# A change to a kernel

A Trainium2 kernel in Tile for eight cores. Each change is traced through the code before it is run; then its result is given, and at the end why.

## The inputs

From the reference program:

~~~python
kernel_name = 'mk_rec_standalone_d1_rec_r8_928428'
~~~

The reference program's inputs, by name, type and shape, before any split over the cores:

~~~text
r_strength: bfloat16 [512, 4, 4]
r_x: bfloat16 [512, 256]
L0_rec_er_W1: bfloat16 [256, 256]
L0_rec_er_b1: bfloat16 [256]
L0_rec_er_g1: bfloat16 [256]
L0_rec_er_be1: bfloat16 [256]
L0_rec_er_W2: bfloat16 [2048, 256]
L0_rec_er_b2: bfloat16 [2048]
L0_rec_ei_W1: bfloat16 [256, 256]
L0_rec_ei_b1: bfloat16 [256]
L0_rec_ei_g1: bfloat16 [256]
L0_rec_ei_be1: bfloat16 [256]
L0_rec_ei_W2: bfloat16 [2048, 256]
L0_rec_ei_b2: bfloat16 [2048]
L0_rec_Wq_r: bfloat16 [512, 512]
L0_rec_bq_r: bfloat16 [512]
L0_rec_Wq_i: bfloat16 [512, 512]
L0_rec_bq_i: bfloat16 [512]
L0_rec_Wk_r: bfloat16 [512, 512]
L0_rec_bk_r: bfloat16 [512]
L0_rec_Wk_i: bfloat16 [512, 512]
L0_rec_bk_i: bfloat16 [512]
L0_rec_Wv_r: bfloat16 [512, 512]
L0_rec_bv_r: bfloat16 [512]
L0_rec_Wv_i: bfloat16 [512, 512]
L0_rec_bv_i: bfloat16 [512]
L0_rec_Wo_r: bfloat16 [512, 512]
L0_rec_bo_r: bfloat16 [512]
L0_rec_Wo_i: bfloat16 [512, 512]
L0_rec_bo_i: bfloat16 [512]
L0_rec_int_Wr: bfloat16 [4, 512, 512]
L0_rec_int_Wi: bfloat16 [4, 512, 512]
L0_rec_meas_Mr: bfloat16 [512, 512]
L0_rec_meas_Mi: bfloat16 [512, 512]
L0_rec_post_W: bfloat16 [512, 512]
L0_rec_post_b: bfloat16 [512]
L0_rec_post_g: bfloat16 [512]
L0_rec_post_be: bfloat16 [512]
~~~

## The kernel

This version passes the check below.

~~~python
import numpy as np
import ml_dtypes
from concourse import mybir
AF = mybir.ActivationFunctionType
OP = mybir.AluOpType
AX = mybir.AxisListType
ET = mybir.EngineType
BF = mybir.dt.bfloat16
F32 = mybir.dt.float32
ALL = ("core_a", "core_b", "hbm")
P = "L0_rec_"
TINY = 2.0 ** -60
LNEXP = "natural_log_exp_and_others"
def input_shard_spec():
    return {"r_x": (ALL, None), "r_strength": (ALL, None, None)}
def _ap(t):
    return t[tuple(slice(None) for _ in t.shape)]
def _consts():
    c = np.zeros((128, 432), np.float32)
    p = np.arange(128)
    c[p, p] = 1.0
    for m in range(64):
        c[m + 64, 128 + m] = 1.0
        c[m, 128 + 64 + m] = -1.0
    c[p, 256 + p % 32] = 1.0
    c[p, 288 + p % 8] = 1.0
    c[p, 296 + p % 64] = 1.0
    c[p, 360 + p % 64] = -1.0
    c[:, 424:432] = np.where(p[:, None] % 8 == np.arange(8)[None], 0.0, -1e30)
    return c.astype(ml_dtypes.bfloat16)
def kernel(tc, ins, outs):
    with tc.manual_schedule(engines={ET.PE, ET.Activation, ET.DVE, ET.SP, ET.Pool}):
        _body(tc, ins, outs)
SEGS = ((0, 2, 256), (1, 4, 128), (3, 8, 64), (7, 8, 64))
QS = ((0, 0, 128, slice(0, 256, 2)), (0, 128, 128, slice(256, 512, 2)), (1, 0, 128, slice(1, 512, 4)),
      (2, 0, 64, slice(3, 512, 8)), (3, 0, 64, slice(7, 512, 8)))
def _body(tc, ins, outs):
    nc = tc.nc
    I = lambda n: _ap(ins[P + n])
    cdram = nc.inline_tensor(_consts(), "kconsts")
    with tc.sbuf_pool(name="w", bufs=1) as wp, tc.sbuf_pool(name="k", bufs=1) as kp, \
            tc.psum_pool(name="ps", bufs=8) as pp:
        def bank(dt=F32, n=512):
            return pp.tile([128, n], dt, name="bank", tag="bank")
        mm = nc.tensor.matmul
        V, A_, G = nc.vector, nc.scalar, nc.gpsimd
        rowt = wp.tile([1, 2, 256], BF, name="rowt")
        one1 = wp.tile([1, 64], BF, name="one1")
        V.memset(one1[:], 1.0)
        browA = wp.tile([128, 128], BF, name="browA")
        V.memset(browA[:], 0.0)
        zero = wp.tile([128, 512], BF, name="zero")
        V.memset(zero[:], 0.0)
        browB = wp.tile([128, 128], BF, name="browB")
        V.memset(browB[:], 0.0)
        cst = wp.tile([128, 432], BF, name="cst")
        ident = cst[:, 0:128]
        perm = cst[:, 128:256]
        msk = cst[:, 288:296]
        d64 = cst[:, 296:360]
        xn = wp.tile([64, 256], BF, name="xn")
        w1n = wp.tile([128, 2, 2, 256], BF, name="w1n")
        a128 = lambda n: I(n).rearrange("(a b) -> a b", b=128)
        a64 = lambda n: I(n).rearrange("(a b) -> a b", b=64)
        w2T = wp.tile([128, 2, 2, 2048], BF, name="w2T")
        w2n = wp.tile([128, 2, 16, 256], BF, name="w2n")
        G.dma_start(out=cst[:], in_=cdram[:, :])
        nc.sync.dma_start(out=xn[:], in_=_ap(ins["r_x"]))
        A_.dma_start(out=w1n[:, 0], in_=I("er_W1").rearrange("(c p) k -> p c k", p=128))
        nc.sync.dma_start(out=w1n[:, 1], in_=I("ei_W1").rearrange("(c p) k -> p c k", p=128))
        for r, t in enumerate(("er", "ei")):
            G.dma_start(out=rowt[:, r], in_=I(t + "_b1").unsqueeze(0))
        for r, t in enumerate(("er", "ei")):
            for g in range(4):
                nc.sync.dma_start(out=w2n[:, r, 4 * g:4 * g + 4],
                                  in_=I(t + "_W2")[512 * g:512 * g + 512].rearrange("(c p) k -> p c k", p=128))
        for r, t in enumerate(("er", "ei")):
            (A_ if r == 0 else G).dma_start(out=browA[2 * r:2 * r + 2, :], in_=a128(t + "_g1"))
            (A_ if r == 0 else G).dma_start(out=browA[4 + 2 * r:6 + 2 * r, :], in_=a128(t + "_be1"))
        for r, t in enumerate(("er", "ei")):
            (A_ if r == 0 else G).dma_start(out=browA[32 + 16 * r:48 + 16 * r, :], in_=a128(t + "_b2"))
        for o, nm in ((0, "bq"), (8, "bk")):
            for r, t in enumerate(("_r", "_i")):
                G.dma_start(out=browB[o:o + 8, 64 * r:64 * r + 64], in_=a64(nm + t))
        for r, t in enumerate(("_r", "_i")):
            G.dma_start(out=browB[16 + 4 * r:20 + 4 * r, :], in_=a128("bv" + t))
        A_.preload_act_table(AF.Gelu)
        st = wp.tile([128, 2, 4], BF, name="st")
        pbt = wp.tile([128, 3, 256], BF, name="pbt")
        pbr = wp.tile([1, 512], BF, name="pbr")
        BD = wp.tile([128, 8, 2, 128], BF, name="BD")
        def late_loads():
            for r, t in enumerate(("_r", "_i")):
                for o, nm in ((32, "bq"), (36, "bk")):
                    G.dma_start(out=browB[o + 2 * r:o + 2 * r + 2, :], in_=a128(nm + t)[0:2])
            for r, t in enumerate(("_r", "_i")):
                G.dma_start(out=browB[24 + 4 * r:28 + 4 * r, :], in_=a128("bo" + t))
            G.memset(BD[:], 0.0)
        def later_loads():
            for i in range(2):
                G.dma_start(out=st[64 * i:64 * i + 64],
                            in_=_ap(ins["r_strength"]).rearrange("b (s i) j -> i b s j", i=2)[i])
            G.dma_start(out=pbr[:], in_=I("post_b").unsqueeze(0))
            for k, t in ((1, "post_g"), (2, "post_be")):
                for o in range(2):
                    G.dma_start(out=pbt[64 * o:64 * o + 64, k],
                                in_=I(t)[256 * o:256 * o + 256].unsqueeze(0).broadcast_to([64, 256]))
        wq = {}
        for nm in ("Wq", "Wk", "Wv", "Wo"):
            wq[nm] = wp.tile([128, 2, 4, 512], BF, name=nm)
            for r, t in enumerate(("_r", "_i")):
                nc.sync.dma_start_transpose(out=wq[nm][:, r], in_=I(nm + t))
        iw = []
        for s, (e0, es, w) in enumerate(SEGS):
            iw.append([wp.tile([128, 4, 4, w], BF, name=f"iw{s}{k}") for k in range(2)])
            for k, t in enumerate(("int_Wr", "int_Wi")):
                nc.sync.dma_start_transpose(out=iw[s][k][:].rearrange("p c n e -> p c (n e)"),
                                            in_=I(t).rearrange("n e k -> (n e) k")[e0::es])
        mw = wp.tile([128, 2, 4, 512], BF, name="mw")
        for r, t in enumerate(("meas_Mr", "meas_Mi")):
            nc.sync.dma_start_transpose(out=mw[:, r], in_=I(t))
        pw = wp.tile([128, 4, 512], BF, name="pw")
        nc.sync.dma_start_transpose(out=pw[:], in_=I("post_W"))
        onec = wp.tile([128, 1], BF, name="onec")
        V.memset(onec[:], 1.0)
        e8 = wp.tile([128, 1], F32, name="e8")
        V.memset(e8[:], 1e-8)
        l8 = wp.tile([128, 1], F32, name="l8")
        V.memset(l8[:], float(np.log(0.125)))
        nh = wp.tile([128, 1], F32, name="nh")
        V.memset(nh[:], -0.5)
        hf = wp.tile([1, 64], F32, name="hf")
        V.memset(hf[:], 0.5)
        tny = wp.tile([128, 1], F32, name="tny")
        V.memset(tny[:], TINY)
        def warm(n, w=512):
            wb = bank()
            for _ in range(n):
                mm(wb[:, 0:w], lhsT=zero[:, 0:128], rhs=zero[:, 0:w], start=True, stop=True)
        def rsqrt_pool(out, in_, eps, sgn=None):
            t = kp.tile([128, 1], F32, name="rsq")
            if sgn is None:
                V.tensor_scalar(t[:], in_, eps, None, OP.add)
            else:
                V.tensor_scalar(t[:], in_, sgn, eps, OP.mult, OP.add)
            G.tensor_tensor(out, t[:], nh[:], OP.pow)
        warm(6)
        tb = bank(BF, 1024)
        for c in range(2):
            nc.tensor.transpose(tb[:, 64 * c:64 * c + 64], xn[:, 128 * c:128 * c + 128], ident[0:64, 0:64])
        xT = wp.tile([128, 2, 64], BF, name="xT")
        V.tensor_copy(xT[:].rearrange("p a b -> p (a b)"), tb[:, 0:128])
        w1T = wp.tile([128, 2, 2, 256], BF, name="w1T")
        for r in range(2):
            tw = bank(BF, 1024)
            for k in range(2):
                for c in range(2):
                    nc.tensor.transpose(tw[:, 256 * k + 128 * c:256 * k + 128 * c + 128],
                                        w1n[:, r, c, 128 * k:128 * k + 128], ident)
            V.tensor_copy(w1T[:, r].rearrange("p a b -> p (a b)"), tw[:, 0:512])
        def w2t(r, g, eng):
            tw = bank(BF, 1024)
            for k in range(2):
                for c in range(4):
                    nc.tensor.transpose(tw[:, 512 * k + 128 * c:512 * k + 128 * c + 128],
                                        w2n[:, r, 4 * g + c, 128 * k:128 * k + 128], ident)
            if eng is None:
                A_.copy(w2T[:, r, 0, 512 * g:512 * g + 512], tw[:, 0:512])
                V.tensor_copy(w2T[:, r, 1, 512 * g:512 * g + 512], tw[:, 512:1024])
            else:
                eng(w2T[:, r, :, 512 * g:512 * g + 512], tw[:].rearrange("p (k m) -> p k m", k=2))
        hp = bank()
        for r in range(2):
            mm(hp[64 * r:64 * r + 64, 0:256], lhsT=one1[:], rhs=rowt[:, r], start=True, stop=False)
        for r in range(2):
            for k in range(2):
                mm(hp[64 * r:64 * r + 64, 0:256], lhsT=xT[:, k, :], rhs=w1T[:, r, k, :], start=False, stop=(k == 1))
        bs = kp.tile([128, 6], F32, name="bs")
        mv = kp.tile([128, 2], F32, name="mv")
        V.bn_stats(bs[:], hp[:, 0:256])
        V.bn_aggr(mv[:], bs[:])
        rst = kp.tile([128, 1], F32, name="rst")
        rsqrt_pool(rst[:], mv[:, 1:2], 1e-5)
        late_loads()
        w2t(0, 0, A_.copy)
        w2t(0, 1, V.tensor_copy)
        bps = bank(BF, 1024)
        nc.tensor.transpose(bps[:, 0:128], browA[:], ident)
        bcA = wp.tile([128, 64], F32, name="bcA")
        xh = wp.tile([128, 256], BF, name="xh")
        V.tensor_scalar(xh[:], hp[:, 0:256], mv[:, 0:1], rst[:], OP.subtract, OP.mult)
        V.tensor_copy(bcA[:], bps[:, 0:64])
        w2t(0, 2, A_.copy)
        w2t(0, 3, V.tensor_copy)
        tp = bank(BF, 1024)
        for c in range(2):
            nc.tensor.transpose(tp[:, 128 * c:128 * c + 128], xh[:, 128 * c:128 * c + 128], ident)
        hT = wp.tile([128, 2, 2, 64], BF, name="hT")
        for r in range(2):
            for c in range(2):
                A_.activation(hT[:, r, c, :], tp[:, 128 * c + 64 * r:128 * c + 64 * r + 64], AF.Gelu,
                              bias=bcA[:, 4 + 2 * r + c:5 + 2 * r + c], scale=bcA[:, 2 * r + c:2 * r + c + 1])
        sT = wp.tile([128, 2, 4, 256], BF, name="sT")
        def sproj(r):
            sps = [bank(), bank()]
            vec = (r,)
            for hb in range(2):
                for cc in range(2):
                    if hb not in vec:
                        a = 32 + 16 * r + 2 * hb + cc
                        sel = ident[:, a:a + 13:4].unsqueeze(1).unsqueeze(3).broadcast_to([128, 8, 4, 8])
                        mm(sps[hb][:, 256 * cc:256 * cc + 256], lhsT=browA[:], rhs=sel, start=(cc == 0), stop=False,
                           skip_group_check=True)
            for n, hb in ((0, 0), (0, 1), (1, 0), (1, 1), (2, 0), (2, 1), (3, 0), (3, 1)):
                for cc in range(2):
                    o = sps[hb][:, 256 * cc:256 * cc + 256].rearrange("p (g n b) -> p n g b", g=8, n=4)[:, n]
                    m0 = n * 512 + (2 * hb + cc) * 128
                    for k in range(2):
                        mm(o, lhsT=w2T[:, r, k, m0:m0 + 128], rhs=hT[:, r, k, :],
                           start=(hb in vec and k == 0 and n == 0 and cc == 0), stop=(k == 1), skip_group_check=True)
                if r == 0 and (n, hb) == (1, 1):
                    w2t(1, 2, V.tensor_copy)
                if n == 3:
                    dst = sT[:, r, 2 * hb:2 * hb + 2, :]
                    if hb in vec:
                        for cc in range(2):
                            a = 32 + 16 * r + 2 * hb + cc
                            V.tensor_tensor(dst[:, cc].rearrange("p (g n b) -> p g n b", g=8, n=4),
                                            sps[hb][:, 256 * cc:256 * cc + 256].rearrange(
                                                "p (g n b) -> p g n b", g=8, n=4),
                                            bcA[:, a:a + 13:4].unsqueeze(1).unsqueeze(3).broadcast_to([128, 8, 4, 8]),
                                            OP.add)
                    else:
                        A_.copy(dst.rearrange("p a b -> p (a b)"), sps[hb][:])
            return sps
        w2t(1, 0, V.tensor_copy)
        w2t(1, 1, A_.copy)
        sproj(0)
        w2t(1, 3, V.tensor_copy)
        sc0, sc1 = sproj(1)
        bpb = bank(BF, 1024)
        nc.tensor.transpose(bpb[:, 0:128], browB[:], ident)
        bcB = wp.tile([128, 40], F32, name="bcB")
        V.tensor_copy(bcB[:], bpb[:, 0:40])
        S = wp.tile([128, 2, 2, 128], BF, name="S")
        def build_s():
            G.tensor_tensor(S[:].rearrange("p a c (j b) -> p (a c j) b", b=64),
                            st[:].rearrange("p a j -> p (a j)").unsqueeze(2).broadcast_to([128, 8, 64]),
                            d64.unsqueeze(1).broadcast_to([128, 8, 64]), OP.mult)
        qT = wp.tile([128, 8, 256], BF, name="qT")
        qP = wp.tile([128, 8, 256], BF, name="qP")
        kT = wp.tile([128, 8, 256], BF, name="kT")
        vv = wp.tile([128, 2, 2, 512], BF, name="vv")
        def proj(nm, dst, bo, hp_, eng):
            ps = bank()
            for q in range(2):
                h = 2 * hp_ + q
                for k in range(4):
                    for r in range(2):
                        mm(ps[64 * r:64 * r + 64, 256 * q:256 * q + 256], lhsT=wq[nm][:, r, k, 64 * h:64 * h + 64],
                           rhs=sT[:, r, k, :], start=(k == 0), stop=(k == 3))
            if eng == 0:
                for q in range(2):
                    h = 2 * hp_ + q
                    A_.activation(dst[:, h, :], ps[:, 256 * q:256 * q + 256], AF.Identity, bias=bcB[:, bo + h:bo + h + 1])
            else:
                V.tensor_tensor(dst[:, 2 * hp_:2 * hp_ + 2, :], ps[:].rearrange("p (a b) -> p a b", a=2),
                                bcB[:, bo + 2 * hp_:bo + 2 * hp_ + 2].unsqueeze(2).broadcast_to([128, 2, 256]), OP.add)
            return ps
        def qturn(hs):
            V.tensor_copy(qP[0:64, hs, :], qT[64:128, hs, :])
            V.tensor_scalar(qP[64:128, hs, :], qT[0:64, hs, :], -1.0, None, OP.mult)
        def pair(nm, dst, r, b0, engs):
            ps = [bank(), bank()]
            for p in range(2):
                for k in range(4):
                    mm(ps[p][:, 0:256], lhsT=wq[nm][:, r, k, 128 * p:128 * p + 128], rhs=sT[:, r, k, :],
                       start=(k == 0), stop=(k == 3))
            b0 += 2 * r
            for p in range(2):
                for o in range(2):
                    sl = slice(64 * o, 64 * o + 64)
                    d, b = dst[64 * r:64 * r + 64, 2 * p + o, :], bcB[sl, b0 + p:b0 + p + 1]
                    if engs[p] == 0:
                        A_.activation(d, ps[p][sl, 0:256], AF.Identity, bias=b)
                    else:
                        V.tensor_scalar(d, ps[p][sl, 0:256], b, None, OP.add)
        def score_mask(sc):
            A_.copy(sc[:].rearrange("p (a b) -> p a b", b=8), cst[:, 424:432].unsqueeze(1).broadcast_to([128, 64, 8]))
        def scores(hc, sc):
            for a in range(2):
                lq = (qT, qP)[a]
                for hh in range(4):
                    h = 4 * hc + hh
                    for t in range(2):
                        c0 = 256 * a + 32 * (2 * hh + t)
                        for j in range(4):
                            g = 128 * t + 32 * j
                            mm(sc[32 * j:32 * j + 32, c0:c0 + 32],
                               lhsT=lq[:, h, g:g + 32], rhs=kT[:, h, g:g + 32], start=False, stop=True,
                               skip_group_check=True)
            return sc
        def softmax_ops(hc, sc):
            red = kp.tile([128, 64], F32, name=f"red{hc}")
            m2 = kp.tile([128, 32], F32, name=f"m2{hc}")
            mg = kp.tile([128, 8, 4], F32, name=f"mg{hc}")
            mx = kp.tile([128, 8], F32, name=f"mx{hc}")
            sm = kp.tile([128, 8], F32, name=f"sm{hc}")
            wt = kp.tile([128, 8, 4], BF, name=f"wt{hc}")
            we = kp.tile([128, 8, 32], BF, name=f"we{hc}")
            wT = kp.tile([128, 8, 32], BF, name=f"wT{hc}")
            def bd(j, eng):
                o = BD[32 * j:32 * j + 32, 4 * hc:4 * hc + 4, :, 32 * j:32 * j + 32].rearrange("p h t f -> p (h t) f")
                eng(o, wT[32 * j:32 * j + 32])
            return dict(
                red=lambda: V.tensor_reduce(red[:], sc[:].rearrange("p (g b) -> p g b", b=8), AX.X, OP.max),
                sq=lambda: V.tensor_tensor(red[:], red[:], red[:], OP.mult),
                m2=lambda: V.tensor_tensor(m2[:], red[:, 0:32], red[:, 32:64], OP.add),
                ln=lambda: A_.activation(m2[:], m2[:], AF.Ln, bias=e8[:]),
                mag=lambda: A_.activation(mg[:].rearrange("p a b -> p (a b)"), m2[:], AF.Exp, bias=l8[:], scale=0.5),
                mx=lambda: V.tensor_reduce(mx[:], mg[:], AX.X, OP.max),
                sub=lambda: V.tensor_tensor(mg[:], mg[:], mx[:].unsqueeze(2).broadcast_to([128, 8, 4]), OP.subtract),
                exp=lambda: A_.activation(mg[:], mg[:], AF.Exp),
                sum=lambda: V.tensor_reduce(sm[:], mg[:], AX.X, OP.add),
                rec=lambda: V.reciprocal(sm[:], sm[:]),
                wt=lambda: V.tensor_tensor(wt[:], mg[:], sm[:].unsqueeze(2).broadcast_to([128, 8, 4]), OP.mult),
                we=lambda: V.tensor_tensor(we[:].rearrange("p a (b c) -> p (a b) c", c=8),
                                           wt[:].rearrange("p a b -> p (a b)").unsqueeze(2).broadcast_to([128, 32, 8]),
                                           msk.unsqueeze(1).broadcast_to([128, 32, 8]), OP.mult),
                tr=lambda: V.transpose(wT[:].rearrange("p a b -> p (a b)"), we[:].rearrange("p a b -> p (a b)")),
                bd0=lambda: [bd(j, V.tensor_copy) for j in range(2)],
                bd1=lambda: [bd(j, V.tensor_copy) for j in range(2, 4)],
                bdx=lambda: [bd(j, e) for j, e in enumerate((V.tensor_copy, V.tensor_copy, V.tensor_copy, G.tensor_copy))],
                bdm=lambda: [bd(j, e) for j, e in enumerate((V.tensor_copy, V.tensor_copy, A_.copy, G.tensor_copy))],
            )
        def steps(ops, names):
            for n in names.split():
                ops[n]()
        def vproj(t, r, eng, between=None):
            ps = bank()
            for k in range(4):
                if k == 2 and between is not None:
                    between()
                mm(ps[:], lhsT=sT[:, r, k, 128 * t:128 * t + 128], rhs=wq["Wv"][:, r, k, :], start=(k == 0), stop=(k == 3))
            (A_.copy if eng == 0 else V.tensor_copy)(vv[:, t, r, :], ps[:])
        oT = [wp.tile([128, 4, 256], BF, name=f"oT{r}") for r in range(2)]
        def attn_out(hc, r, obs):
            for cc in range(2):
                ob = obs[r, cc] = bank()
                for t in range(2):
                    for par in range(2):
                        h = 4 * hc + 2 * cc + par
                        mm(ob[64 * par:64 * par + 64, 128 * t:128 * t + 128],
                           lhsT=vv[:, t, r, 64 * h:64 * h + 64], rhs=BD[:, h, t, :], start=True, stop=True)
        def out_evac(hc, r, cc, ob, eng):
            b = bcB[:, 16 + 4 * r + 2 * hc + cc:17 + 4 * r + 2 * hc + cc]
            if eng == 0:
                A_.activation(oT[r][:, 2 * hc + cc, :], ob[:, 0:256], AF.Identity, bias=b)
            else:
                V.tensor_scalar(oT[r][:, 2 * hc + cc, :], ob[:, 0:256], b, None, OP.add)
        aT = [wp.tile([128, 4, 4, 2, 32], BF, name=f"aT{r}") for r in range(3)]
        wops = {}
        def wo(hc, r, ep, e2s=(0, 1)):
            if hc == 0 and e2s[0] == 0:
                wops[r, ep] = bank()
            ps = wops[r, ep]
            for e2 in e2s:
                ec = 2 * ep + e2
                o = ps[:, 256 * e2:256 * e2 + 256].rearrange("p (n g f) -> p g n f", n=4, g=8)
                for c in (2 * hc, 2 * hc + 1):
                    mm(o, lhsT=wq["Wo"][:, r, c, 128 * ec:128 * ec + 128], rhs=oT[r][:, c, :],
                       start=(c == 0 and e2 == 0), stop=(c == 3), skip_group_check=True)
            if hc == 1:
                b0 = 24 + 4 * r + 2 * ep
                dst = aT[r][:, 2 * ep:2 * ep + 2].rearrange("p e n t f -> p e (n t f)")
                if r == 1:
                    for e2 in range(2):
                        A_.activation(dst[:, e2], ps[:, 256 * e2:256 * e2 + 256], AF.Identity,
                                      bias=bcB[:, b0 + e2:b0 + e2 + 1])
                else:
                    V.tensor_tensor(dst, ps[:].rearrange("p (e f) -> p e f", e=2),
                                    bcB[:, b0:b0 + 2].unsqueeze(2).broadcast_to([128, 2, 256]), OP.add)
        def neg(ep):
            V.tensor_scalar(aT[2][:, 2 * ep:2 * ep + 2].rearrange("p e n t f -> p (e n t f)"),
                            aT[1][:, 2 * ep:2 * ep + 2].rearrange("p e n t f -> p (e n t f)"), -1.0, None, OP.mult)
        RI = [None] * len(QS)
        def integ(q_, w):
            s, c0, wd, _ = QS[q_]
            if RI[q_] is None:
                RI[q_] = bank()
            kq = [(k, q) for k in range(4) for q in range(2)]
            if q_ == 0:
                kq = [(k + 2 * g, q) for g in range(2) for q in (1, 0) for k in range(2)]
            for i, (k, q) in enumerate(kq):
                a = aT[((0, 2), (1, 0))[q][w]]
                for n in range(4):
                    h, f = 64 * (n % 2), 2 * wd * q + wd * (n // 2)
                    mm(RI[q_][h:h + 64, f:f + wd], lhsT=a[:, k, n].rearrange("p t f -> p (t f)"),
                       rhs=iw[s][w][:, k, n, c0:c0 + wd], start=(w == 0 and i == 0 and n < 2),
                       stop=(w == 1 and k == 3), skip_group_check=True)
        class Part:
            def __init__(self, i):
                self.i = i
                self.wd = wd = QS[i][2]
                self.F = F = 2 * wd
                self.sq = wp.tile([128, 2, F], BF, name=f"sqr{i}")
                self.rib = wp.tile([128, 2, F], BF, name=f"rib{i}")
                self.m2 = wp.tile([128, F], BF, name=f"mq{i}")
                self.lg = wp.tile([128, F], F32, name=f"lg{i}")
                self.rv = wp.tile([128, F], BF, name=f"rv{i}")
                self.z = wp.tile([128, F], BF, name=f"z{i}")
                self.u = wp.tile([128, 2, F], BF, name=f"u{i}")
                self.c = wp.tile([128, 2, F], BF, name=f"c{i}")
            def sqr(self):
                A_.activation(self.sq[:].rearrange("p q f -> p (q f)"), RI[self.i][:, 0:2 * self.F], AF.Square)
            def sqsum(self):
                V.tensor_tensor(self.m2[:], self.sq[:, 0], self.sq[:, 1], OP.add)
            def evac(self, eng):
                eng(self.rib[:].rearrange("p q f -> p (q f)"), RI[self.i][:, 0:2 * self.F])
            def isz(self):
                V.tensor_scalar(self.z[:], self.m2[:], 0.0, None, OP.is_equal)
            def ln(self):
                A_.activation(self.lg[:], self.m2[:], AF.Ln, bias=tny[:])
            def exp(self):
                A_.activation(self.rv[:], self.lg[:], AF.Exp, scale=-0.5)
            def unit(self):
                V.tensor_tensor(self.u[:], self.rib[:], self.rv[:].unsqueeze(1).broadcast_to([128, 2, self.F]), OP.mult)
            def mix_u(self):
                self.A = bank()
                wd = self.wd
                av = self.A[:, 0:2 * self.F].rearrange("p (q d e) -> p q d e", q=2, d=2)
                for d in range(2):
                    for i in range(2):
                        mm(av[:, :, d], lhsT=S[:, i, d], rhs=self.u[:, :, wd * i:wd * i + wd],
                           start=(d == 0 and i == 0), stop=(i == 1), skip_group_check=True)
            def mix_z(self, zsep=False):
                self.C = bank()
                wd = self.wd
                for d in range(2):
                    for i in range(2):
                        mm(self.C[:, wd * d:wd * d + wd], lhsT=S[:, i, d], rhs=self.z[:, wd * i:wd * i + wd],
                           start=(d == 0 and i == 0), stop=(zsep and i == 1), skip_group_check=True)
            def vsum1(self):
                V.tensor_tensor(self.rv[:], self.c[:, 0], self.c[:, 1], OP.add)
            def vsum2(self):
                V.tensor_tensor(self.rv[:], self.C[:, 0:self.F], self.rv[:], OP.add)
            def dots(self):
                V.tensor_tensor(self.c[:].rearrange("p q f -> p (q f)"), self.A[:, 0:2 * self.F],
                                self.u[:].rearrange("p q f -> p (q f)"), OP.mult)
            def dsum(self):
                for q in range(2):
                    mm(self.C[:, 0:self.F], lhsT=ident, rhs=self.c[:, q], start=False, stop=(q == 1),
                       skip_group_check=True)
            def ccopy(self):
                A_.copy(self.rv[:], self.C[:, 0:self.F])
            def weigh(self, eng, copied=False, qs=(0, 1)):
                out = tq[:, :, :, QS[self.i][3]].rearrange("p t q e -> p q t e")
                cv = (self.rv[:] if copied else self.C[:, 0:self.F]).rearrange("p (t e) -> p t e", t=2)
                for q in qs:
                    eng.tensor_tensor(out[:, q], self.rib[:, q].rearrange("p (t e) -> p t e", t=2), cv, OP.mult)
        tq = wp.tile([128, 2, 2, 512], BF, name="tq")
        def tail():
            sps = [bank() for _ in range(4)]
            s3 = wp.tile([128, 4, 3, 64], BF, name="s3")
            for q in range(2):
                for d in range(4):
                    for i in range(2):
                        mm(sps[d][:, 64 * q:64 * q + 64], lhsT=tq[:, i, q, 128 * d:128 * d + 128], rhs=d64,
                           start=(i == 0 and q == 0), stop=(i == 1), skip_group_check=True)
            for d in range(4):
                (V.tensor_copy if d % 2 == 0 else A_.copy)(s3[:, d, 1:3].rearrange("p q b -> p (q b)"), sps[d][:, 0:128])
            V.tensor_scalar(s3[:, :, 0], s3[:, :, 2], -1.0, None, OP.mult)
            ssq = wp.tile([128, 4, 2, 64], BF, name="ssq")
            V.tensor_tensor(ssq[:], s3[:, :, 1:3], s3[:, :, 1:3], OP.mult)
            amp = wp.tile([128, 4, 64], BF, name="amp")
            npb = bank()
            ocs = ((0, 1), (2,), (3,))
            mps = [bank() for _ in ocs]
            po = bank()
            am_ = bank()
            def meas(g):
                for w, k in ((0, 1), (1, 0)):
                    for d in range(4):
                        for x, oc in enumerate(ocs[g]):
                            mm(mps[g][:, 128 * x:128 * x + 128], lhsT=mw[:, w, d, 128 * oc:128 * oc + 128],
                               rhs=s3[:, d, k:k + 2].rearrange("p q b -> p (q b)"),
                               start=(w == 0 and d == 0 and x == 0), stop=(w == 1 and d == 3), skip_group_check=True)
            meas(0)
            for d in range(4):
                for q in range(2):
                    for o in range(2):
                        mm(npb[64 * o:64 * o + 64, 0:1], lhsT=ssq[:, d, q, :], rhs=onec[:],
                           start=(d == 0 and q == 0), stop=(d == 3 and q == 1), skip_group_check=True)
                    mm(npb[0:1, 8:72], lhsT=onec[:], rhs=ssq[:, d, q, :], start=False, stop=(d == 3 and q == 1),
                       skip_group_check=True)
            meas(1)
            meas(2)
            msq = [kp.tile([128, len(o), 2, 64], F32, name=f"msq{g}") for g, o in enumerate(ocs)]
            ma = [kp.tile([128, len(o), 64], F32, name=f"ma{g}") for g, o in enumerate(ocs)]
            pws = kp.tile([128, 4], F32, name="pws")
            junk = wp.tile([128, 512], BF, name="junk")
            for k in range(2):
                A_.activation(junk[:], pw[:, k], AF.Copy, accum_out=pws[:, k:k + 1])
            V.tensor_reduce(pws[:, 2:4], pw[:, 2:4], AX.X, OP.add)
            def msquare(g):
                A_.activation(msq[g][:].rearrange("p o q b -> p (o q b)"), mps[g][:, 0:128 * len(ocs[g])], AF.Square)
                V.tensor_tensor(ma[g][:], msq[g][:, :, 0, :], msq[g][:, :, 1, :], OP.add)
            def mlog(g):
                A_.activation(ma[g][:], ma[g][:], AF.Ln, bias=tny[:])
            def mroot(g):
                A_.activation(amp[:, ocs[g][0]:ocs[g][-1] + 1], ma[g][:], AF.Exp, scale=0.5)
            nr = kp.tile([1, 64], F32, name="nr")
            V.tensor_scalar(nr[:], npb[0:1, 8:72], 1e-8, None, OP.add)
            nrm = kp.tile([1, 64], BF, name="nrm")
            G.tensor_tensor(nrm[:], nr[:], hf[:], OP.pow)
            en = kp.tile([128, 1], F32, name="en")
            V.tensor_scalar(en[:], npb[:, 0:1], 1e-5, 1e-13, OP.mult, OP.add)
            pwb = kp.tile([128, 4], BF, name="pwb")
            V.tensor_scalar(pwb[:], pws[:], 1.0 / 512, None, OP.mult)
            msquare(0)
            msquare(1)
            mlog(0)
            msquare(2)
            mlog(1)
            mroot(0)
            mlog(2)
            mroot(1)
            mroot(2)
            for o in range(2):
                mm(po[64 * o:64 * o + 64, 0:256], lhsT=nrm[:], rhs=pbr[:, 256 * o:256 * o + 256], start=True, stop=False,
                   skip_group_check=True)
                mm(am_[64 * o:64 * o + 64, 0:1], lhsT=nrm[:], rhs=pbm[:], start=True, stop=False, skip_group_check=True)
            for k in range(4):
                for o in range(2):
                    mm(po[64 * o:64 * o + 64, 0:256], lhsT=amp[:, k, :], rhs=pw[:, k, 256 * o:256 * o + 256],
                       start=False, stop=(k == 3), skip_group_check=True)
                for o in range(2):
                    mm(am_[64 * o:64 * o + 64, 0:1], lhsT=amp[:, k, :], rhs=pwb[:, k:k + 1], start=False, stop=(k == 3),
                       skip_group_check=True)
            ms = kp.tile([128, 1], F32, name="ms")
            A_.activation(junk[:, 0:256], po[:, 0:256], AF.Square, scale=float(512 ** -0.5), accum_out=ms[:])
            A_.preload_act_table(AF.Gelu)
            me = kp.tile([128, 1], F32, name="me")
            V.tensor_scalar(me[:], am_[:, 0:1], -1.0, None, OP.mult)
            m2 = kp.tile([128, 1], F32, name="m2")
            V.tensor_tensor(m2[:], me[:], me[:], OP.mult)
            em = kp.tile([128, 1], F32, name="em")
            V.tensor_tensor(em[:], en[:], m2[:], OP.subtract)
            oth = kp.tile([128, 1], F32, name="oth")
            for o in range(2):
                a, b = slice(64 * o, 64 * o + 64), slice(64 - 64 * o, 128 - 64 * o)
                V.scalar_tensor_tensor(oth[a], ms[b], ms[a], em[a], OP.add, OP.add)
            rs2 = kp.tile([128, 1], F32, name="rs2")
            G.tensor_tensor(rs2[:], oth[:], nh[:], OP.pow)
            yg = kp.tile([128, 256], BF, name="yg")
            V.scalar_tensor_tensor(yg[:], po[:, 0:256], me[:], pbt[:, 1, :], OP.add, OP.mult)
            yf = kp.tile([128, 256], BF, name="yf")
            V.scalar_tensor_tensor(yf[:], yg[:], rs2[:], pbt[:, 2, :], OP.mult, OP.add)
            return yf
        pair("Wq", qT, 0, 32, (0, 0))
        later_loads()
        build_s()
        pair("Wq", qT, 1, 32, (0, 1))
        qturn(slice(0, 4))
        proj("Wq", qT, 0, 2, 0)
        proj("Wq", qT, 0, 3, 1)
        qturn(slice(4, 8))
        score_mask(sc0)
        score_mask(sc1)
        pair("Wk", kT, 0, 36, (0, 1))
        pair("Wk", kT, 1, 36, (0, 1))
        A_.preload_act_table_set(LNEXP)
        proj("Wk", kT, 8, 2, 0)
        s0 = softmax_ops(0, scores(0, sc0))
        steps(s0, "red sq m2 ln mag")
        proj("Wk", kT, 8, 3, 1)
        steps(s0, "mx sub exp")
        vproj(0, 1, 0)
        s1 = softmax_ops(1, scores(1, sc1))
        vproj(1, 1, 0)
        steps(s0, "sum")
        steps(s1, "red")
        steps(s0, "rec")
        steps(s1, "sq")
        steps(s0, "wt")
        steps(s1, "m2 ln mag")
        steps(s0, "we tr bdx")
        steps(s1, "mx sub")
        vproj(0, 0, 0)
        steps(s1, "exp")
        ob0, ob1 = {}, {}
        def out01():
            attn_out(0, 1, ob0)
            out_evac(0, 1, 0, ob0[1, 0], 0)
            out_evac(0, 1, 1, ob0[1, 1], 0)
        vproj(1, 0, 0, out01)
        steps(s1, "sum rec wt we tr bdx")
        wo(0, 1, 0)
        wo(0, 1, 1, (0,))
        attn_out(0, 0, ob0)
        wo(0, 1, 1, (1,))
        out_evac(0, 0, 0, ob0[0, 0], 0)
        out_evac(0, 0, 1, ob0[0, 1], 1)
        for r in (1, 0):
            attn_out(1, r, ob1)
            for cc in range(2):
                out_evac(1, r, cc, ob1[r, cc], cc)
        wo(0, 0, 0)
        wo(0, 0, 1)
        wo(1, 1, 0)
        wo(1, 0, 0)
        wo(1, 1, 1)
        wo(1, 0, 1)
        neg(0)
        neg(1)
        pbf = kp.tile([1, 1], F32, name="pbf")
        V.tensor_reduce(pbf[:], pbr[:], AX.X, OP.add)
        pbm = kp.tile([1, 1], BF, name="pbm")
        V.tensor_scalar(pbm[:], pbf[:], 1.0 / 512, None, OP.mult)
        Q = [Part(i) for i in range(len(QS))]
        cp = V.tensor_copy
        q0, q1, q2, q3, q4 = Q
        integ(0, 0)
        integ(0, 1)
        q0.sqr()
        q0.sqsum()
        q0.evac(cp)
        q0.isz()
        q0.ln()
        q0.exp()
        q0.unit()
        integ(1, 0)
        integ(1, 1)
        q1.sqr()
        q1.sqsum()
        q1.evac(cp)
        q1.isz()
        q1.ln()
        q1.exp()
        integ(2, 0)
        q0.mix_u()
        q0.mix_z(True)
        q0.dots()
        q1.unit()
        q0.vsum1()
        q0.vsum2()
        q0.weigh(G, True)
        integ(2, 1)
        q2.sqr()
        q1.mix_u()
        q1.mix_z(True)
        q2.evac(A_.copy)
        q2.sqsum()
        q1.dots()
        q2.ln()
        q2.exp()
        integ(3, 0)
        integ(3, 1)
        q1.vsum1()
        q2.unit()
        q3.sqr()
        q3.sqsum()
        q1.vsum2()
        q1.weigh(G, True)
        q2.isz()
        q3.ln()
        q3.evac(A_.copy)
        q3.isz()
        integ(4, 0)
        integ(4, 1)
        q4.sqr()
        q4.sqsum()
        q4.evac(A_.copy)
        q2.mix_u()
        q2.mix_z()
        q2.dots()
        q3.exp()
        q4.ln()
        q4.exp()
        q3.unit()
        q4.isz()
        q2.dsum()
        q2.ccopy()
        q2.weigh(G, True)
        q3.mix_u()
        q3.mix_z()
        q4.unit()
        q4.mix_u()
        q4.mix_z()
        q3.dots()
        q4.dots()
        q3.dsum()
        warm(1, 128)
        q4.dsum()
        q3.weigh(V)
        q4.weigh(V)
        warm(1)
        yo = wp.tile([128, 256], BF, name="yo")
        every = wp.tile([128, 8, 256], BF, name="every")
        ov = _ap(outs[0]).rearrange("(r b) (o f) -> o b r f", r=8, o=2)
        parts = [slice(32 * i, 32 * i + 32) for i in range(4)]
        with tc.collective(replica_groups=[list(range(8))], shared_outs=[every[p] for p in parts], sems=len(parts)) as cc:
            y = tail()
            A_.activation(yo[:], y[:], AF.Gelu)
            for i, p in enumerate(parts):
                cc.remote_dma_broadcast_einops(every[p], yo[p], remote_sem=cc.sems[i], repeat="R p f -> S p R f")
            for i, p in enumerate(parts):
                cc.wait_inc(cc.sems[i], 16, acquire=[every[p]])
        for i, p in enumerate(parts):
            (nc.sync if i % 2 == 0 else A_).dma_start(out=ov[p.start // 64, p.start % 64:p.start % 64 + p.stop - p.start],
                                                      in_=every[p])
~~~

## The check

Each version is built for the chip and then run in the instruction-level simulator with its race detector on. The run must end, and the outputs must be finite and agree with the reference within bounds. A version can fail by a data race, a semaphore race, a deadlock, NaN or inf, wrong values, a read of memory that it has not written, or a refusal by the build. The simulator fills memory that was never written with NaN and refuses most reads of bytes that still belong to an earlier tile. Tile gives a tile its slot at its first write; tiles of one tag take their slots in the order in which the code first writes them, while other ready work may be reordered; a deadlock over slots is found when the kernel is built. The race detector takes semaphore waits and drains, with what follows from them, as order. Queue order serves between TensorE's matmuls and transposes, except in the row-tile case below; on another engine it does not order a compute instruction's write after an earlier compute instruction's read, whatever the distance. It also counts as data races, when nothing orders them, two engines on one PSUM bank and 32-partition quadrant, reads included; two matmuls from different row tiles of one tiling mode into one bank and quadrant; and two Pool instructions in which different Q7 cores both read or both write the same 16 partitions, the cores being counted from each operand's start partition. A wait on an engine's compute instruction covers its earlier compute instructions. Most reads of SBUF or PSUM bytes last written under another tensor's name are refused, padding included.

## Change 1, to the kernel above

~~~diff
--- before.py
+++ after.py
@@ -129,8 +129,6 @@
         V.memset(l8[:], float(np.log(0.125)))
         nh = wp.tile([128, 1], F32, name="nh")
         V.memset(nh[:], -0.5)
-        hf = wp.tile([1, 64], F32, name="hf")
-        V.memset(hf[:], 0.5)
         tny = wp.tile([128, 1], F32, name="tny")
         V.memset(tny[:], TINY)
         def warm(n, w=512):
@@ -472,6 +470,10 @@
             V.tensor_scalar(s3[:, :, 0], s3[:, :, 2], -1.0, None, OP.mult)
             ssq = wp.tile([128, 4, 2, 64], BF, name="ssq")
             V.tensor_tensor(ssq[:], s3[:, :, 1:3], s3[:, :, 1:3], OP.mult)
+            ss1 = wp.tile([128, 4, 64], BF, name="ss1")
+            V.tensor_tensor(ss1[:], ssq[:, :, 0], ssq[:, :, 1], OP.add)
+            ss2 = wp.tile([128, 2, 64], BF, name="ss2")
+            V.tensor_tensor(ss2[:], ss1[:, 0:2], ss1[:, 2:4], OP.add)
             amp = wp.tile([128, 4, 64], BF, name="amp")
             npb = bank()
             ocs = ((0, 1), (2,), (3,))
@@ -486,15 +488,14 @@
                                rhs=s3[:, d, k:k + 2].rearrange("p q b -> p (q b)"),
                                start=(w == 0 and d == 0 and x == 0), stop=(w == 1 and d == 3), skip_group_check=True)
             meas(0)
-            for d in range(4):
-                for q in range(2):
-                    for o in range(2):
-                        mm(npb[64 * o:64 * o + 64, 0:1], lhsT=ssq[:, d, q, :], rhs=onec[:],
-                           start=(d == 0 and q == 0), stop=(d == 3 and q == 1), skip_group_check=True)
-                    mm(npb[0:1, 8:72], lhsT=onec[:], rhs=ssq[:, d, q, :], start=False, stop=(d == 3 and q == 1),
-                       skip_group_check=True)
             meas(1)
             meas(2)
+            for d in range(2):
+                mm(npb[0:1, 8:72], lhsT=onec[:], rhs=ss2[:, d, :], start=(d == 0), stop=(d == 1), skip_group_check=True)
+            for o in range(2):
+                for d in range(2):
+                    mm(npb[64 * o:64 * o + 64, 0:1], lhsT=ss2[:, d, :], rhs=onec[:], start=(o == 1 and d == 0),
+                       stop=(d == 1), skip_group_check=True)
             msq = [kp.tile([128, len(o), 2, 64], F32, name=f"msq{g}") for g, o in enumerate(ocs)]
             ma = [kp.tile([128, len(o), 64], F32, name=f"ma{g}") for g, o in enumerate(ocs)]
             pws = kp.tile([128, 4], F32, name="pws")
@@ -510,9 +511,7 @@
             def mroot(g):
                 A_.activation(amp[:, ocs[g][0]:ocs[g][-1] + 1], ma[g][:], AF.Exp, scale=0.5)
             nr = kp.tile([1, 64], F32, name="nr")
-            V.tensor_scalar(nr[:], npb[0:1, 8:72], 1e-8, None, OP.add)
             nrm = kp.tile([1, 64], BF, name="nrm")
-            G.tensor_tensor(nrm[:], nr[:], hf[:], OP.pow)
             en = kp.tile([128, 1], F32, name="en")
             V.tensor_scalar(en[:], npb[:, 0:1], 1e-5, 1e-13, OP.mult, OP.add)
             pwb = kp.tile([128, 4], BF, name="pwb")
@@ -523,20 +522,18 @@
             msquare(2)
             mlog(1)
             mroot(0)
+            A_.activation(nr[:], npb[0:1, 8:72], AF.Ln, bias=e8[0:1])
             mlog(2)
             mroot(1)
+            A_.activation(nrm[:], nr[:], AF.Exp, scale=0.5)
             mroot(2)
-            for o in range(2):
-                mm(po[64 * o:64 * o + 64, 0:256], lhsT=nrm[:], rhs=pbr[:, 256 * o:256 * o + 256], start=True, stop=False,
-                   skip_group_check=True)
-                mm(am_[64 * o:64 * o + 64, 0:1], lhsT=nrm[:], rhs=pbm[:], start=True, stop=False, skip_group_check=True)
-            for k in range(4):
+            for k in range(5):
                 for o in range(2):
-                    mm(po[64 * o:64 * o + 64, 0:256], lhsT=amp[:, k, :], rhs=pw[:, k, 256 * o:256 * o + 256],
-                       start=False, stop=(k == 3), skip_group_check=True)
+                    mm(po[64 * o:64 * o + 64, 0:256], lhsT=amp[:, k, :] if k < 4 else nrm[:],
+                       rhs=(pw[:, k] if k < 4 else pbr)[:, 256 * o:256 * o + 256], start=(k == 0), stop=(k == 4))
                 for o in range(2):
-                    mm(am_[64 * o:64 * o + 64, 0:1], lhsT=amp[:, k, :], rhs=pwb[:, k:k + 1], start=False, stop=(k == 3),
-                       skip_group_check=True)
+                    mm(am_[64 * o:64 * o + 64, 0:1], lhsT=amp[:, k, :] if k < 4 else nrm[:],
+                       rhs=pwb[:, k:k + 1] if k < 4 else pbm[:], start=(k == 0), stop=(k == 4))
             ms = kp.tile([128, 1], F32, name="ms")
             A_.activation(junk[:, 0:256], po[:, 0:256], AF.Square, scale=float(512 ** -0.5), accum_out=ms[:])
             A_.preload_act_table(AF.Gelu)
~~~

### Trace

1. The hunks in order.
 - Setup: `hf` [1,64] and its memset go away.
 - `tail`, after `ssq`: new SBUF tiles `ss1` [128,4,64] and `ss2` [128,2,64], both BF, each written by one Vector add.
 - Matmuls: the 24 `npb` matmuls between `meas(0)` and `meas(1)` become six after `meas(2)`: two into `npb[0:1, 8:72]`, then two each into `npb[0:64, 0:1]` and `npb[64:128, 0:1]`. Start flags change, as does the first-write order in tag `bank`.
 - `nr`/`nrm`: the Vector add and Pool `pow` are removed; two ScalarE activations, `Ln` with bias `e8[0:1]` and `Exp` with scale 0.5, are placed among the `mlog`/`mroot` calls.
 - `po`/`am_`: the `nrm` term moves from first to fifth (k = 4), with `start=(k == 0)`, `stop=(k == 4)` and no `skip_group_check`.

2. `hf`: the only reader was `G.tensor_tensor(nrm[:], nr[:], hf[:], OP.pow)`, which is removed as well. `nh` keeps its own memset and its readers. Nothing dangles.

3. `ss1`, `ss2`: `ssq` is [128,4,2,64], so `ssq[:, :, 0]` and `ssq[:, :, 1]` are each [128,4,64], matching `ss1`. `ss1[:, 0:2]` and `ss1[:, 2:4]` are [128,2,64], matching `ss2`. All start at partition 0, so the two SBUF inputs share a quadrant. Each is fully written before its reader, and Tile orders the chain. Is the BF sum refused as low precision? `sqsum` already forms a BF `tensor_tensor` add, and this is the same elementwise instruction, not a reduction. The sum is ssq over d and q: ss2[0] holds d = 0,2 and ss2[1] holds d = 1,3, and the matmuls add both. The rounding is a few parts per thousand on positive terms, and it reaches only the bias scale and the epsilon term. Closed.

4. Slot order for tag `bank`. Formerly the first writes in `tail` were four `sps`, `mps[0]`, `npb`, `mps[1]`, `mps[2]`, `po`, `am_`. Now they are four `sps`, `mps[0..2]`, `npb`, `po`, `am_`. From `mps[0]` onward that is six tiles. The `sps` tiles are released after the `s3` copies, which come before every `meas` matmul, since `s3` is their operand. The earlier Q tiles are released by `weigh` and the evacuations, whose results feed `sps`. No cycle forms.

5. The six `npb` matmuls by hand, on one bank. Shapes: `onec` is [128,1], `ss2[:, d, :]` is [128,64].
 - First trip, d = 0: `mm(npb[0:1, 8:72], lhsT=onec[:], ..., start=(d == 0))`, output M = 1. The Trainium skill's PSUM page says a starting matmul clears written bits over the bank times the quadrants it writes, that is M rounded up to 32 partitions. Here that is partitions 0-31 only. It then sets bits for columns 8-71 in quadrant 0.
 - d = 1: no start, accumulates on partition 0. Correct.
 - o = 0, d = 0: output `npb[0:64, 0:1]`, `start=(o == 1 and d == 0)` is False. Partitions 0-31 are quadrant 0, column 0 is clear, so it overwrites. Partitions 32-63 are quadrant 1.
 - o = 0, d = 1: accumulates.
 - o = 1, d = 0: start True, output partitions 64-127, clears quadrants 2 and 3. d = 1 accumulates. Correct.

6. Question: which instruction clears quadrant 1 of this bank for the new tile? Not the M = 1 start (quadrant 0 only) and not the o = 1 start (quadrants 2, 3). No other `npb` write exists, and no memset of `npb` is printed. In the old code, `start=(d == 0 and q == 0)` held for both o, so the pair covered all four quadrants. Quadrant 1 therefore keeps the bits of whichever tile held the slot before.

7. Are those bits set at column 0? By count, `npb` is about the 73rd `bank` tile, so all eight slots have been reused. The recent holders write column 0 across all 128 partitions with fp32-output matmuls: `warm` (`wb[:, 0:w]`), the A and C tiles (S and `ident` operands have 128 columns), `RI` (h = 0 and 64), and `sps` (`sps[d][:, 0:64]`, M = 128). Each sets quadrant 1's column 0 bit. Engine reads or writes do not clear it. So whichever slot is taken, the o = 0, d = 0 matmul adds to an earlier tile's bytes in partitions 32-63.

8. What does that give? The addition is a read of bytes last written under another tensor's name, which the check refuses. Could the old bytes be harmless? If the slots rotate strictly, the 73rd tile follows the 65th, the final `warm(1)`, whose product is zero; the sum would then be numerically right. Slot choice comes from the free pool, though, and the refusal concerns whose bytes are read, not their value. If the accumulate were not counted as a read, `en = npb*1e-5 + 1e-13` would carry the old bytes into `oth` for rows 32-63, scaled by 1e-5, and their effect would range from nil to wrong values.

9. `nr` and `nrm`: `Ln` reads `npb[0:1, 8:72]`, row 0, written by the two M = 1 matmuls, with bias `e8[0:1]` (1e-8, memset at setup). `Exp` with scale 0.5 gives the square root of norm squared plus 1e-8, as before. Both functions are in the preloaded `LNEXP` set. Vector reads `npb[:, 0:1]` for `en` in the same bank and quadrant 0: a collision? Both are accesses of one tile, and Tile serializes same-bank pairs of two engines within a tensor. Closed.

10. `po` and `am_`: at k = 0, o = 0 clears quadrants 0-1 and o = 1 clears 2-3, so each half's group stays intact through k = 4. At k = 4 the lhsT is `nrm` [1,64] and the rhs is `pbr` [1,256] or `pbm` [1,1]: K = 1 in a group with K = 128, one after another. That mix is not two row tiles of one tiling mode, as the full-height matmul uses all the rows. The groups in separate quadrants need no skip flag for correctness; `hp` builds two open halves the same way. `amp` for all four k is written by the three `mroot` calls before it is used. Closed.

11. Weighing. The one fault is certain in its mechanism on every schedule: `npb[32:64, 0:1]` is never started, and its first matmul accumulates on the bytes of the bank's previous tile. The likeliest first report is a refused read of another tile's data. Next is wrong values if the accumulate is let through, and a pass is possible if the old bytes are zero or their 1e-5 share is small. The forecast is G.

Verdict before the run: it reads memory that it has not written, or goes out of bounds (chance of passing: 23 in 100).

### Result

The version read memory that it had not written, or went out of bounds.

~~~text
concourse.bass_interp.WorkerFailure: Worker process crashed during simulation: 1 (exit code 1), 2 (exit code 1), 3 (exit code 1), 4 (exit code 1), 5 (exit code 1), 6 (exit code 1), 7 (exit code 1), 8 (exit code 1)
Worker 1 raised RuntimeError: Attempt to read data for psum tensor bank_1389 (id: 70) accessed memory that's potentially conflicting with
- bank_1332 (line 44, id: 63)
(The other workers' errors are in this exception's `raised`, and on stderr.)
~~~

## Trying a fix

Steps 6 and 7 found it. Counting `bank()` calls from one, 70 is `npb`, so `bank_1389` (id 70) likely is that tile, and `bank_1332` (id 63) is `q4.C`, the slot's earlier holder: the unstarted column 0 of partitions 32-63 adds to its bytes.

~~~diff
--- before.py
+++ after.py
@@ -491,10 +491,10 @@
             meas(1)
             meas(2)
-            for d in range(2):
-                mm(npb[0:1, 8:72], lhsT=onec[:], rhs=ss2[:, d, :], start=(d == 0), stop=(d == 1), skip_group_check=True)
             for o in range(2):
                 for d in range(2):
-                    mm(npb[64 * o:64 * o + 64, 0:1], lhsT=ss2[:, d, :], rhs=onec[:], start=(o == 1 and d == 0),
+                    mm(npb[64 * o:64 * o + 64, 0:1], lhsT=ss2[:, d, :], rhs=onec[:], start=(d == 0),
                        stop=(d == 1), skip_group_check=True)
+            for d in range(2):
+                mm(npb[0:1, 8:72], lhsT=onec[:], rhs=ss2[:, d, :], start=False, stop=(d == 1), skip_group_check=True)
             msq = [kp.tile([128, len(o), 2, 64], F32, name=f"msq{g}") for g, o in enumerate(ocs)]
             ma = [kp.tile([128, len(o), 64], F32, name=f"ma{g}") for g, o in enumerate(ocs)]
~~~

The two M = 64 starts clear all four quadrants of the bank before anything else is written there. The row sum then finds columns 8 to 71 clear in quadrant 0, overwrites once and adds once, as the unchanged kernel did. The count stays at six matmuls and no tile is added. What remains is a second fault hidden behind the first, in the `nr` and `nrm` activations or in the reordered `po` and `am_` groups; none was found by reading. Chance of passing: 90 in 100.

The patched version passed the check.

The pass confirms that starting both halves of `npb` removes the refused read; the patched version was not run on a chip. It cures the fault and gives up only the change's issue order. Giving o = 0 its start while keeping the row sum first should also serve, since a start clears bits and not bytes and the row sum is then complete; it was not tried. The forecast's "overwrites once and adds once, as the unchanged kernel did" is off: that kernel overwrote once and added seven times. Nor do both starts come before anything else is written: the matmul of o = 0, d = 1 stands between them, in quadrants 0 and 1, which the first start has already cleared. Flags and order were not tested apart.

## Why change 1 failed

The Trainium skill's PSUM page decides it: on trn2 a start clears written bits in the bank only for the 32-partition quadrants that it writes, and a matmul without a start adds where a bit is still set. Before the change `start=(d == 0 and q == 0)` held for both o and protected every quadrant. By the same page a chip would add the stale value with no error; the size of that error was not run.

The trace in hindsight. The forecast was right. Step 6 decided it by asking what clears quadrant 1, and step 7 showed why its bits are set. One overreach: step 4 says the `s3` copies "come before every `meas` matmul"; the first one, d = 0, reads only `s3[:, 0, 1:3]`, so the copies for d = 1 to 3 need not precede it. The conclusion drawn there, no cycle, is settled by the run reaching simulation. Step 8's case of strict rotation, with the zero `warm(1)` as predecessor, which the step itself doubts, likely does not hold: the earlier holder was likely `q4`'s `C`, first written before both late `warm` calls. Step 7's count of 73 holds by first write, a different order from that of the `bank()` calls.

To carry over. When matmuls sharing a PSUM bank are reordered or their start flags move, list for each 32-partition quadrant the first writer and check that it starts there, or that on trn2 the region was set to zero first and no matmul there starts, and that no later start falls inside a group still open in that quadrant; a one-row start clears only its own quadrant on trn2.
